# A change to a kernel

A Trainium2 kernel in raw Bass. Each change is traced through the code before it is run; then its result is given, and at the end why.

## The inputs

From the reference program:

~~~python
kernel_name = 'mk_adj_preln_d1_adj_r2_5e1ae0'
~~~

The reference program's inputs, by name, type and shape:

~~~text
x: float32 [32, 256, 512]
adj: float32 [32, 256, 256]
L0_gnn_n2e_q_w: float32 [512, 512]
L0_gnn_n2e_q_b: float32 [512]
L0_gnn_n2e_k_w: float32 [512, 512]
L0_gnn_n2e_k_b: float32 [512]
L0_gnn_n2e_v_w: float32 [512, 512]
L0_gnn_n2e_v_b: float32 [512]
L0_gnn_e2n_q_w: float32 [512, 512]
L0_gnn_e2n_q_b: float32 [512]
L0_gnn_e2n_k_w: float32 [512, 512]
L0_gnn_e2n_k_b: float32 [512]
L0_gnn_e2n_v_w: float32 [512, 512]
L0_gnn_e2n_v_b: float32 [512]
L0_gnn_norm1_g: float32 [512]
L0_gnn_norm1_b: float32 [512]
L0_gnn_norm2_g: float32 [512]
L0_gnn_norm2_b: float32 [512]
L0_gnn_norm3_g: float32 [512]
L0_gnn_norm3_b: float32 [512]
L0_gnn_ffn_w1: float32 [2048, 512]
L0_gnn_ffn_b1: float32 [2048]
L0_gnn_ffn_w2: float32 [512, 2048]
L0_gnn_ffn_b2: float32 [512]
~~~

## The kernel

This version passes the check below. Parts that the changes do not touch are left out, as marked.

~~~python
from contextlib import ExitStack
import concourse.bass as bass
from concourse import mybir
F32 = mybir.dt.float32
F32R = mybir.dt.float32r
BF16 = mybir.dt.bfloat16
ALU = mybir.AluOpType
ACT = mybir.ActivationFunctionType
AX_X = mybir.AxisListType.X
P = 128
B, N, D, H = 32, 256, 512, 8
HD = D // H
FF = 4 * D
DC = D // P
NT = N // P
PAIRS = H // 2
# ... lines 17 to 23 left out
GROUPS = 8
BN_S, BN_A = 6, 2
BLOCK = 32
ROW_STEP = 4 * D
QUAD = 4
QUADS = H // QUAD
SIDE_PIECES = [
    ([(2, 0), (2, 1), (3, 0)], [(3, 1), (4, 0)], [(4, 1)]),
# ... lines 32 to 37 stand in the diff
LAST_SPLITS = [([6, 7], [], []), ([], [], [])]
# ... lines 39 to 45 stand in the diff
    engine.sem_inc(passed, 1)
class FeedWeights:
    PARTS = 8
    HALVES = 2 * PARTS
    SIZE = FF
    ORDER = [0, 2, 4, 6, 8, 9, 10, 1, 3, 11, 5, 7, 12, 13, 14, 15]
    FIRST = 4
# ... lines 53 to 59 stand in the diff
        self.lo_ready = ctx.enter_context(nc.semaphore("feed_lo_ready"))
    def place(self, i):
# ... lines 62 to 64 left out
    def count(self, m):
        return self.ORDER.index(m) + 1
# ... lines 67 to 70 left out
    def source(self, m):
# ... lines 72 to 75 left out
        first = (n - DC) * 4 * P + (m % 2) * 2 * P
# ... lines 77 to 87 left out
class Half:
    def __init__(self, att, batch, par, pos, before=None, side=None, ahead=True, turn=None):
        self.att, self.batch, self.par, self.pos = att, batch, par, pos
        self.before, self.side, self.ahead, self.turn = before, side, ahead, turn
        self.head0 = pos * H
        self.slot = slot_of(att, batch)
        self.is_first = att == 1 and isinstance(batch, int) and batch == 0
        self.is_second = att == 1 and isinstance(batch, int) and batch == 1
        self.is_last = att == 2 and self.slot == 1
# ... lines 97 to 104 stand in the diff
        self.slot = slot_of(att, batch)
        if att == 1:
            self.index = max(2 * batch - 1, 0)
        else:
            self.index = 2 * B - 1 if batch == B - 1 else 2 * batch + 2
# ... lines 110 to 116 stand in the diff
        return "qk"[j // 4], 2 * (j % 2)
def first_half(k, par, before=True, side=True, ahead=True):
    return Half(1, k, par, 2 * k - 1,
                before=Half(2, k - 2, par, 2 * k - 2) if before else None,
                side=Side(2, k - 1, 1 - par) if side else None, ahead=ahead,
                turn=Side(1, k + 1, 1 - par) if k + 1 < B else None)
def second_half(k, par, side=True, ahead=True):
    return Half(2, k, par, 2 * k + 2,
                before=Half(1, k + 1, 1 - par, 2 * k + 1),
# ... lines 126 to 133 left out
class Rows:
    def __init__(self, nc, ctx):
        def sb(name, shape, dt=F32):
            return ctx.enter_context(nc.sbuf_tensor(name, shape, dt))
        def sem(name):
            return ctx.enter_context(nc.semaphore(name))
# ... lines 140 to 144 left out
        self.pe_again = nc.alloc_sbuf_tensor_at("pe_again", [P, NT, D], F32, offset=place + 4 * NT * D)
# ... lines 146 to 148 left out
        self.blocks = nc.alloc_sbuf_tensor_at("blocks", [P, DC, N], F32, offset=place)
        self.turned = nc.alloc_sbuf_tensor_at("turned", [P, 2, N], F32, offset=place + 4 * DC * N)
# ... lines 151 to 168 left out
        self.heads_ps = [ctx.enter_context(nc.psum_tensor(f"heads_ps{i}", [P, 512], F32)) for i in range(2)]
# ... lines 170 to 187 left out
        self.s_passed = {"sp": sem("rows_passed_sp"), "dve": sem("rows_passed_dve")}
# ... lines 189 to 220 left out
    def residual(self, pool, h, src):
        pool.wait_ge(self.s_rows, (h.pos + 1) * PAIRS)
        for t in range(NT):
            r = self.rows[h.slot][:, :, t * P:(t + 1) * P]
            pool.wait_ge(self.s_biased, NT * h.pos + t + 1)
            add = pool.tensor_tensor(r, r, src[:, t, :].rearrange("p (c n) -> p c n", c=PAIRS), ALU.add)
        add.then_inc(self.s_res, 1)
    def row_moments(self, dve, h):
# ... lines 229 to 236 left out
        dve.tensor_scalar(self.row_var[:, :], self.row_mv[:, :, 1], LN_EPS, None, ALU.add).then_inc(self.s_row_var, 1)
# ... lines 238 to 261 left out
    def store_node(self, sp, half, node_rows):
# ... lines 263 to 268 left out
        hold(sp, self.s_passed["sp"])
def attention_part(nc, x, adj, adj_t, w, columns, bv1_row, bv2_row, peeled_rows, node_rows, ff_columns, feed, late):
    with ExitStack() as ctx:
        def sb(name, shape, dt=F32):
            return ctx.enter_context(nc.sbuf_tensor(name, shape, dt))
        def ps(name):
            return ctx.enter_context(nc.psum_tensor(name, [P, 512], F32))
        def sem(name):
            return ctx.enter_context(nc.semaphore(name))
        taken = [0]
        def place(chunks, width):
            start = taken[0]
            taken[0] += chunks * width
            return feed.words(start, chunks * width).rearrange("p (c n) -> p c n", c=chunks)
        w_hi, w_lo = {}, {}
        for n in WEIGHTS:
            w_hi[n], w_lo[n] = place(DC, D), place(DC, D)
# ... lines 286 to 288 left out
        k_lo = {1: sb("k1_lo", [P, PAIRS, N], F32R), 2: late.qk[3]}
        pe_t_hi, pe_t_lo = [], []
        for i in range(2):
# ... lines 292 to 297 stand in the diff
        pe_again, blocks, turned, adj_raw = late.pe_again, late.blocks, late.turned, late.adj_raw
        mask = {a: sb(f"mask{a}", [P, NT, N], BF16) for a in (1, 2)}
        shared = (nc.sbuf_base + 31) // 32 * 32
        probs = sb("probs", [P, QUAD, NT, N])
        assert nc.sbuf_base == shared + 4 * QUAD * NT * N
        probs_t_hi = sb("probs_t_hi", [P, QUAD, NT, N], F32R)
        probs_t_lo = nc.alloc_sbuf_tensor_at("probs_t_lo", [P, QUAD, NT, N], F32R, offset=shared)
        late.rows[2] = sb("rows2", [P, PAIRS, NT * P])
        rows, heads_ps, inv_sums, ident, neg_half = late.rows, late.heads_ps, late.inv_sums, late.ident, late.neg_half
        bv_row = {a: sb(f"bv{a}_row", [P, D]) for a in (1, 2)}
        col = {n: sb(f"{n}_col", [P, DC]) for n in COLUMN_VECTORS}
# ... lines 309 to 312 left out
        bias_parts = sb("bias_parts", [P, 2 * DC])
        quad_ps = [ps(f"quad_ps{i}") for i in range(QUAD)]
        proj_ps = [ps(f"proj_ps{i}") for i in range(2)]
# ... lines 316 to 322 stand in the diff
        s_w_bias = sem("weight_bias_products")
        s_b_bcast = sem("bias_broadcast")
        s_consts = sem("constants_ready")
        s_biases = sem("biases_ready")
        s_x = sem("x_loaded")
# ... lines 328 to 342 left out
        s_group = sem("proj_group_done")
        s_hi = sem("proj_hi_ready")
        s_lo = sem("proj_lo_ready")
# ... lines 346 to 352 left out
        s_res, s_ln = late.s_res, late.s_ln
        s_ff_columns = sem("ff_columns_loaded")
        s_passed = {e: sem(f"passed_{e}") for e in ("sp", "pool", "dve")}
        edge_rows = nc.dram_tensor("edge_rows", [N, D], F32).ap()
# ... lines 357 to 362 stand in the diff
        def mask_number(att, batch):
            if att == 1:
                return 0 if isinstance(batch, int) and batch == 0 else 2 * batch - 1
            if isinstance(batch, int) and batch == B - 1:
                return 2 * B - 1
            return 2 * batch + 2
        def schedule(do_setup, do_project, do_half, do_drain):
# ... lines 370 to 377 stand in the diff
            end = second_half(B - 2, 0, side=False, ahead=False)
            end.side = Side(2, B - 1, 1)
            do_half(end)
            do_project(end.side)
            last = last_half(end)
# ... lines 383 to 388 stand in the diff
            def load_x(batch, par):
                hold(sp, s_passed["sp"])
                sp.dma_start(pe[par][:, :, :], x[bass.ds(batch * N, N), :].rearrange(
                    "(t p) d -> p t d", p=P)).then_inc(s_x, 16)
            def load_adj(att, batch):
                src = adj_t if att == 1 else adj
                hold(sp, s_passed["sp"])
                sp.dma_start(adj_raw[:, :, :], src[bass.ds(batch * N, N), :].rearrange(
                    "(t p) n -> p t n", p=P)).then_inc(s_adj, 16)
# ... lines 398 to 402 left out
            def load_blocks(side):
                if side.att == 1:
                    sp.wait_ge(s_pe_stored, (side.batch + 1) * 16)
                    src = peeled_rows[side.batch * N:(side.batch + 1) * N, :]
                else:
                    sp.wait_ge(s_edge_stored, side.batch * 16 * NT)
                    src = edge_rows[:, :]
# ... lines 410 to 422 left out
            def load_feed(*halves):
                for i in halves:
                    at = feed.place(i)[0]
                    if i >= 2:
                        sp.wait_ge(feed.lo_ready, max(i - 1, 1) + (i == 3))
# ... lines 428 to 456 stand in the diff
                    store_pe(2, 0)
            def half(h):
                if h.att == 2:
                    if not h.is_last:
                        sp.wait_ge(s_mask, mask_number(2, h.batch + 1))
                        hold(sp, s_passed["sp"])
# ... lines 463 to 471 left out
                    if h.ahead:
                        sp.wait_ge(s_res, h.before.pos + 1)
# ... lines 474 to 476 left out
                        sp.wait_ge(s_x, (h.batch + 3) * 16)
# ... lines 478 to 482 left out
                    if h.is_before_last:
                        load_z_blocks()
                    if h.is_last:
                        late.store_node(sp, h.before, node_rows)
                elif h.is_first:
# ... lines 488 to 493 stand in the diff
                    load_adj(1, 2)
                    sp.wait_ge(s_res, 1)
                    hold(sp, s_passed["sp"])
                    sp.wait_ge(s_pe_stored, 32)
                    hold(sp, s_passed["sp"])
                    load_x(2, 0)
                else:
# ... lines 501 to 508 left out
                    if h.is_last_edges:
                        sp.wait_ge(s_res, 2 * B - 4)
                        load_feed(0)
                        sp.wait_ge(s_b_lo, Side(2, B - 2, 0).turned + 2)
                        load_feed(1, 2)
                    late.store_node(sp, h.before, node_rows)
            def load_z_blocks():
                sp.wait_ge(feed.lo_ready, 2)
                hold(sp, s_passed["sp"])
                sp.wait_ge(s_mask, 2 * B)
# ... lines 519 to 528 left out
        def _(pool):
# ... lines 530 to 536 left out
            def setup():
                pool.memset(ident[:, :], 0.0).then_inc(s_consts, 1)
                pool.wait_ge(s_consts, 1)
                pool.affine_select(out=ident[:, :], in_=ident[:, :], compare_op=ALU.not_equal, fill=1.0,
                                   base=0, pattern=[[-1, P]], channel_multiplier=1).then_inc(s_consts, 1)
# ... lines 542 to 549 left out
            def bias_ahead(h):
                if h.att == 2:
                    pool.wait_ge(s_pe_again, (h.batch + 1) * 16)
# ... lines 553 to 558 stand in the diff
            def split_turned(side):
                hi, lo = (pe_t_hi[side.par], pe_t_lo[side.par]) if side.att == 1 else (edge_t_hi, edge_t_lo)
                if side.att == 1:
                    pool.wait_ge(s_group, Side(2, side.batch - 2, side.par).first + 4)
                else:
                    pool.wait_ge(s_group, Side(2, side.batch - 1, side.par).first + GROUPS)
                for j in range(2):
                    raw = blocks[:, 0:2, :] if j else turned[:, :, :]
                    s = (slice(None), slice(2 * j, 2 * j + 2), slice(None))
                    pool.wait_ge(s_turned, side.turned + j + 1)
                    pool.tensor_copy(hi[s], raw).then_inc(s_b_hi, 1)
                    pool.wait_ge(s_b_hi, side.turned + j + 1)
                    pool.tensor_tensor(lo[s], raw, hi[s].bitcast(F32), ALU.subtract).then_inc(s_b_lo, 1)
# ... lines 572 to 604 left out
        def _(pe_eng):
            mm, tr = pe_eng.matmul, pe_eng.transpose
# ... lines 607 to 610 left out
            def side_piece(side, j, c):
                m, bank = side.first + j, proj_ps[j % 2]
                last = None
                if j < 2:
# ... lines 615 to 623 left out
                    for t in range(NT):
                        src = pe[side.par][:, t, chunk * P:(chunk + 1) * P] if side.att == 1 else \
# ... lines 626 to 630 left out
                if c == 0:
                    at_least(pe_eng, s_hi, m - 1)
                    at_least(pe_eng, s_lo, m - 1)
                    if side.by_pe and j in ((4, 5) if side.late else (2, 3)):
                        pe_eng.wait_ge(s_t_hi, side.turned + j % 2 + 1)
                        pe_eng.wait_ge(s_t_lo, side.turned + j % 2 + 1)
                if j < 6:
# ... lines 638 to 642 left out
                    for d in range(DC):
                        if c == 0 and d % 2 == 0 and j == (2 if side.att == 1 else 4) and not side.by_pe:
                            pe_eng.wait_ge(s_b_hi, side.turned + d // 2 + 1)
                            pe_eng.wait_ge(s_b_lo, side.turned + d // 2 + 1)
                        if side.by_pe and (j, c, d) == (4 if side.late else 2, 0, 2):
                            pe_eng.wait_ge(s_t_hi, side.turned + 2)
                            pe_eng.wait_ge(s_t_lo, side.turned + 2)
# ... lines 650 to 660 left out
            def scores(h, p):
                if p == 0:
                    first = Side(h.att, h.batch, h.par).first
                    pe_eng.wait_ge(s_hi, first + 6)
                    pe_eng.wait_ge(s_lo, first + 6)
# ... lines 666 to 682 left out
            def weigh_values(h, p):
                if p == 0:
                    first = Side(h.att, h.batch, h.par).first
                    pe_eng.wait_ge(s_hi, first + GROUPS)
                    pe_eng.wait_ge(s_lo, first + GROUPS)
                at_least(pe_eng, s_rows, h.pos * PAIRS + p - 1)
                for a in range(2):
# ... lines 690 to 692 left out
                    out = heads_ps[p % 2][:, a * N:(a + 1) * N]
                    for j in range(NT):
                        v = v_both[h.slot][:, j, u, :]
# ... lines 696 to 717 stand in the diff
                side = Side(1, 0, 0)
                for what, n in SETUP_ORDER:
                    if what == "g":
                        if n in (2, 3, 6):
                            pe_eng.wait_ge(s_w_hi, {2: 2, 3: 4, 6: 6}[n])
# ... lines 723 to 735 stand in the diff
                    for j, c in h.pieces[q][place]:
                        side_piece(h.side, j, c)
            def half(h):
                for q in range(QUADS):
                    scores(h, 2 * q)
                    scores(h, 2 * q + 1)
# ... lines 742 to 754 stand in the diff
            def drain(h):
                pass
            schedule(setup, project, half, drain)
        @block.scalar
        def _(act):
            def project_hi(side, j):
                m, bank = side.first + j, proj_ps[j % 2]
                if j < 2:
                    act.wait_ge(s_turn_ps, side.turned + j + 1)
# ... lines 764 to 768 left out
                if j < 6:
                    kind, pair0 = side.projection(j)
                    for c in range(2):
                        src, ch = bank[:, c * N:(c + 1) * N], pair0 + c
# ... lines 773 to 776 left out
                else:
                    t = j - 6
                    act.activation(v_parts(side.slot, t, 0), bank[:, :].rearrange("p (c a d) -> p c a d", c=PAIRS, a=2),
                                   ACT.Copy).then_inc(s_hi, 1)
# ... lines 781 to 788 left out
            def probs_hi(h, u):
                act.wait_ge(s_probs_t, h.head0 + u + 1)
                at_least(act, s_pv, h.head0 + u - u % QUAD)
                act.activation(probs_t_hi[:, u % QUAD, :, :].rearrange("p t n -> p (t n)"), quad_ps[u % QUAD][:, :],
                               ACT.Copy).then_inc(s_pt_hi, 1)
            def x_relu(batch, par):
                act.wait_ge(s_x_shift, batch + 1)
                for t in range(NT):
                    last = act.activation(pe[par][:, t, :], pe[par][:, t, :], ACT.Relu,
                                          bias=x_shift[:, t:t + 1], scale=x_rstd[:, t:t + 1])
# ... lines 799 to 830 stand in the diff
                    for j in h.splits[q][place]:
                        project_hi(h.side, j)
            def half(h):
                for q in range(QUADS):
                    if q == 0 and h.before is not None:
                        late.heads_across(act, h.before, PAIRS - 1)
# ... lines 837 to 844 left out
                    for u in range(q * QUAD, (q + 1) * QUAD):
                        probs_hi(h, u)
# ... lines 847 to 854 stand in the diff
                    if h.is_before_last and q in feed.AT_QUADS_END:
                        for i in feed.AT_QUADS_END[q]:
# ... lines 857 to 864 left out
        def _(dve):
            def project_lo(side, j):
                m, bank = side.first + j, proj_ps[j % 2]
                if j < 2:
                    dve.wait_ge(s_t_hi, side.turned + j + 1)
                    hi, lo = (pe_t_hi[side.par], pe_t_lo[side.par]) if side.att == 1 else (edge_t_hi, edge_t_lo)
                    s = (slice(None), slice(2 * j, 2 * j + 2), slice(None))
                    dve.tensor_tensor(lo[s].rearrange("p c n -> p (c n)"), bank[:, :],
                                      hi[s].rearrange("p c n -> p (c n)").bitcast(F32), ALU.subtract).then_inc(s_t_lo, 1)
                    return
                dve.wait_ge(s_hi, m + 1)
                if j < 6:
                    kind, pair0 = side.projection(j)
                    for c in range(2):
                        src, ch = bank[:, c * N:(c + 1) * N], pair0 + c
# ... lines 880 to 883 left out
                    last.then_inc(s_lo, 1)
                else:
                    t = j - 6
                    dve.tensor_tensor(v_parts(side.slot, t, 1), bank[:, :].rearrange("p (c a d) -> p c a d", c=PAIRS, a=2),
                                      v_parts(side.slot, t, 0).bitcast(F32), ALU.subtract).then_inc(s_lo, 1)
# ... lines 889 to 898 left out
            def probs_lo(h, u):
                dve.wait_ge(s_pt_hi, h.head0 + u + 1)
                dve.tensor_tensor(probs_t_lo[:, u % QUAD, :, :].rearrange("p t n -> p (t n)"), quad_ps[u % QUAD][:, :],
                                  probs_t_hi[:, u % QUAD, :, :].rearrange("p t n -> p (t n)").bitcast(F32),
                                  ALU.subtract).then_inc(s_pt_lo, 1)
# ... lines 904 to 907 left out
            def x_moments(batch, par):
                dve.wait_ge(s_x, (batch + 1) * 16)
# ... lines 910 to 916 left out
                dve.tensor_scalar(x_var[:, :], x_mv[:, :, 1], LN_EPS, None, ALU.add).then_inc(s_x_var, 1)
# ... lines 918 to 921 left out
            def turn_blocks(side):
                dve.wait_ge(s_blocks, (side.turned // 2 + 1) * 16 * (P // BLOCK))
                for j in range(2):
                    out = blocks[:, 0:2, :] if j else turned[:, :, :]
                    if j:
                        dve.wait_ge(s_turned, side.turned + 1)
# ... lines 928 to 973 stand in the diff
                m, at = feed.ORDER[i], feed.place(i)[0]
                dve.wait_ge(feed.hi_ready, i + 1)
# ... lines 976 to 990 stand in the diff
                    for j in h.splits[q][place]:
                        project_lo(h.side, j)
            def half(h):
                for q in range(QUADS):
# ... lines 995 to 1010 left out
                    for u in range(q * QUAD, (q + 1) * QUAD):
                        probs_lo(h, u)
                        if u % QUAD < 2 and ended is not None:
                            if u == QUAD and h.att == 2 and not h.is_last:
                                dve.wait_ge(s_pe_again, (h.batch + 1) * 16)
                            late.head_rows(dve, ended, (2 * q - 2 + u % QUAD) % PAIRS)
# ... lines 1017 to 1024 stand in the diff
                        for i in feed.AT_QUADS_END[q]:
# ... lines 1026 to 1032 left out
def feed_forward_part(nc, x, node_rows, feed, late, row_vectors, out):
    with ExitStack() as ctx:
        def sb(name, shape, dt=F32):
            return ctx.enter_context(nc.sbuf_tensor(name, shape, dt))
        def ps(name):
            return ctx.enter_context(nc.psum_tensor(name, [P, 512], F32))
        def sem(name):
            return ctx.enter_context(nc.semaphore(name))
# ... lines 1041 to 1055 left out
        f_passed = {e: sem(f"ff_passed_{e}") for e in ("sp", "dve")}
# ... lines 1057 to 1080 left out
        def schedule(do_setup, do_pass, loop):
# ... lines 1082 to 1084 left out
            with loop(1, PASSES // 2 - 1) as i:
                do_pass(2 * i, 0, i)
# ... lines 1087 to 1092 stand in the diff
            def load(dst, src, r, s):
                hold(sp, f_passed["sp"])
                sp.dma_start(dst[:, :, :], src[bass.ds(r * ROWS, ROWS), :].rearrange(
                    "(t p) d -> p t d", p=P)).then_inc(s, 16)
            def load_blocks(r):
                hold(sp, f_passed["sp"])
# ... lines 1099 to 1103 left out
            def load_feed(i):
                at = feed.place(i)[0]
# ... lines 1106 to 1108 left out
                sp.dma_start(feed_stage[at - 2], feed.source(feed.ORDER[i])).then_inc(feed.staged[at], 16)
            def setup():
# ... lines 1111 to 1114 left out
                for dst, src in zip((gain2, bias2, gain3, bias3, b2_row), row_vectors):
                    sp.dma_start(dst[:, :], src.to_broadcast([P, D])).then_inc(f_vec, 16)
            def do_pass(r, par, i, last=False):
                if not last:
# ... lines 1119 to 1129 left out
                    if isinstance(r, int) and r == 0:
                        for i in range(feed.FIRST + 5, feed.HALVES):
                            load_feed(i)
                        sp.wait_ge(feed.lo_ready, feed.HALVES)
# ... lines 1134 to 1145 left out
        def _(pool):
            def setup():
                pool.memset(neg_half2[:, :], -0.5).then_inc(f_const, 1)
                pool.wait_ge(f_vec, 16 * 5)
                pool.tensor_tensor(bias2[:, :], bias2[:, :], b2_row[:, :], ALU.add).then_inc(f_b2, 1)
# ... lines 1151 to 1163 left out
            def do_pass(r, par, i, last=False):
# ... lines 1165 to 1172 left out
                for t in range(RT):
                    pool.tensor_tensor(xr[par][:, t, :], xr[par][:, t, :], bias3[:, :], ALU.add).then_inc(f_x_bias, 1)
# ... lines 1175 to 1177 left out
                for t in range(RT):
                    pool.wait_ge(f_node_step, r * RT + t + 1)
                    pool.tensor_tensor(z[par][:, t, :], z[par][:, t, :], bias2[:, :], ALU.add).then_inc(f_node, 1)
# ... lines 1181 to 1186 left out
        def _(pe_eng):
            mm, tr = pe_eng.matmul, pe_eng.transpose
# ... lines 1189 to 1238 left out
        def _(act):
            def feed_hi(i):
                at, loads = feed.place(i)
                act.wait_ge(feed.staged[at], 16 * loads)
# ... lines 1243 to 1260 left out
        def _(dve):
# ... lines 1262 to 1265 left out
            def feed_lo(i):
                m, at = feed.ORDER[i], feed.place(i)[0]
                dve.wait_ge(feed.hi_ready, i + 1)
                dve.tensor_tensor(feed.half(m, 1), feed_stage[at - 2].rearrange("p t d -> p (t d)"),
                                  feed.half(m, 0).bitcast(F32), ALU.subtract).then_inc(feed.lo_ready, 1)
# ... lines 1271 to 1290 left out
            def spread(r):
# ... lines 1292 to 1296 left out
                dve.tensor_scalar(var[:, :], mv[:, :, 1], LN_EPS, None, ALU.add).then_inc(f_var, 1)
            def normalise(r, par):
                dve.wait_ge(f_rstd, r + 1)
                for t in range(RT):
                    dve.tensor_scalar(z[par][:, t, :], z[par][:, t, :], mv[:, t, 0:1], rstd[:, t:t + 1],
                                      ALU.subtract, ALU.mult).then_inc(f_norm, 1)
# ... lines 1303 to 1338 left out
        feed = FeedWeights(nc, ctx, w1, w2)
        late = Rows(nc, ctx)
# ... lines 1341 to 1377 left out
~~~

## The check

Each version is built for the chip and then run in the instruction-level simulator with its race detector on. The run must end, and the outputs must be finite and agree with the reference within bounds. A version can fail by a data race, a semaphore race, a deadlock, NaN or inf, wrong values, a read of memory that it has not written, or a refusal by the build. The simulator fills memory that was never written with NaN and refuses most reads of bytes that still belong to an earlier tile. The race detector takes semaphore waits and drains, with what follows from them, as order. Queue order serves between TensorE's matmuls and transposes, except in the row-tile case below; on another engine it does not order a compute instruction's write after an earlier compute instruction's read, whatever the distance. It also counts as data races, when nothing orders them, two engines on one PSUM bank and 32-partition quadrant, reads included; two matmuls from different row tiles of one tiling mode into one bank and quadrant; and two Pool instructions in which different Q7 cores both read or both write the same 16 partitions, the cores being counted from each operand's start partition. A wait on an engine's compute instruction covers its earlier compute instructions. Most reads of SBUF or PSUM bytes last written under another tensor's name are refused, padding included.

## Change 1, to the kernel above

~~~diff
--- before.py
+++ after.py
@@ -32,6 +32,10 @@
     ([(5, 0), (5, 1), (6, 0)], [(6, 1), (7, 0), (7, 1)], []),
 ]
 SIDE_SPLITS = [([2], [3], [4]), ([5], [6, 7], [])]
+SECOND_PIECES = [([(2, 0), (2, 1), (3, 0)], [(3, 1)], []), ([], [], [])]
+SECOND_SPLITS = [([2], [3], []), ([], [], [])]
+FIRST_EDGES_PIECES = [(j, c) for j in (0, 1, 4, 5, 6, 7) for c in range(2)]
+FIRST_EDGES_SPLITS = [0, 1, 4, 5, 6, 7]
 END_PIECES = [([(2, 0), (2, 1), (3, 0)], [(3, 1)], []), ([], [(0, 0), (0, 1), (1, 0), (1, 1)], [])]
 END_SPLITS = [([2], [3], []), ([], [0, 1], [])]
 LAST_PIECES = [([(6, 1), (7, 0), (7, 1)], [], []), ([], [], [])]
@@ -39,7 +43,11 @@
 BETWEEN_PIECES, BETWEEN_SPLITS = [(4, 0), (4, 1), (5, 0), (5, 1), (6, 0)], [4, 5]
 TURNS = [(0, 0), (0, 1), (1, 0), (1, 1)]
 SETUP_ORDER = [("w", 0), ("w", 1), ("g", 0), ("g", 1), ("w", 2), ("w", 3), ("g", 2), ("w", 4), ("g", 3), ("w", 5),
-               ("g", 4), ("w", 6), ("g", 5), ("w", 7), ("g", 6), ("w", 8), ("g", 7), ("w", 9), ("w", 10), ("w", 11)]
+               ("g", 4), ("g", 5), ("g", 6), ("g", 7)]
+SETUP_WEIGHTS = 6
+WEIGHTS_AT_QUADS = {0: 6, 1: 7}
+WEIGHTS_MID, WEIGHTS_END = (8, 9), (10, 11)
+W_PLACES = 6
 COLUMN_VECTORS = ["n2e_q_b", "n2e_k_b", "e2n_q_b", "e2n_k_b", "norm1_g", "norm1_b"]
 WEIGHTS = ["n2e_q_w", "n2e_k_w", "n2e_v_w", "e2n_q_w", "e2n_k_w", "e2n_v_w"]
 def hold(engine, passed):
@@ -53,7 +61,9 @@
     AT_QUADS_EDGES = {0: (0,), 1: (1, 2)}
     AT_QUADS_END = {1: (3,)}
     def __init__(self, nc, ctx, w1, w2):
+        self.base = (nc.sbuf_base + 31) // 32 * 32
         self.region = ctx.enter_context(nc.sbuf_tensor("matrices", [P, 2 * self.PARTS * self.SIZE], F32R))
+        assert nc.sbuf_base == self.base + 8 * self.PARTS * self.SIZE
         self.w1_dram, self.w2_dram = w1, w2
         self.staged = [ctx.enter_context(nc.semaphore(f"feed_staged{i}")) for i in range(4)]
         self.hi_ready = ctx.enter_context(nc.semaphore("feed_hi_ready"))
@@ -97,8 +107,10 @@
         self.own_turn = self.is_first or (att == 2 and batch == 0)
         self.is_before_last = att == 2 and batch == B - 2
         self.is_last_edges = att == 1 and batch == B - 1
-        self.pieces = END_PIECES if self.is_before_last else LAST_PIECES if self.is_last else SIDE_PIECES
-        self.splits = END_SPLITS if self.is_before_last else LAST_SPLITS if self.is_last else SIDE_SPLITS
+        self.pieces = END_PIECES if self.is_before_last else LAST_PIECES if self.is_last else \
+            SECOND_PIECES if self.is_second else SIDE_PIECES
+        self.splits = END_SPLITS if self.is_before_last else LAST_SPLITS if self.is_last else \
+            SECOND_SPLITS if self.is_second else SIDE_SPLITS
 class Side:
     def __init__(self, att, batch, par):
         self.att, self.batch, self.par = att, batch, par
@@ -110,7 +122,7 @@
         self.first = (GROUPS - 2) * self.index - 2
         self.by_pe = self.index < 4 or self.index == 2 * B - 1
         self.turned = 2 * min(self.index, 4) if self.by_pe else 2 * (self.index - 4)
-        self.late = self.index == 2 * B - 1
+        self.late = self.index in (2, 2 * B - 1)
     def projection(self, j):
         if self.att == 1:
             return "qk"[j % 2], 2 * ((j - 2) // 2)
@@ -292,6 +304,8 @@
             pe_t_hi.append(place(DC, N))
             pe_t_lo.append(place(DC, N))
         edge_t_hi, edge_t_lo = place(DC, N), place(DC, N)
+        w_extra = [nc.alloc_sbuf_tensor_at(f"w_extra{i}", [P, NT, D], F32, offset=feed.base + 4 * (taken[0] + i * NT * D))
+                   for i in range(2)]
         v_both = {1: sb("v1", [P, NT, H, P], F32R),
                   2: place(NT, H * P).rearrange("p t (h n) -> p t h n", h=H)}
         pe = late.pe
@@ -316,7 +330,7 @@
         feed_stage = [pe[0][:, :, :].rearrange("p t d -> p (t d)"), blocks[:, :, :].rearrange("p c n -> p (c n)")]
         s_columns = sem("columns_loaded")
         s_bv = sem("value_biases_loaded")
-        s_stage = [sem(f"weights_staged{i}") for i in range(2)]
+        s_stage = [sem(f"weights_staged{i}") for i in range(W_PLACES)]
         s_w_hi = sem("weights_hi")
         s_w_lo = sem("weights_lo")
         s_w_scaled = sem("weights_scaled")
@@ -357,6 +371,11 @@
         HALVES = 2 * len(WEIGHTS)
         CH = DC // 2
         stage = [rows[a][:, :, :].rearrange("p (c a) n -> p c (a n)", c=CH) for a in (1, 2)]
+        stage += [pe_again[:, :, :], blocks[:, :, :].rearrange("p (c a) n -> p c (a n)", c=CH)]
+        stage += [w_extra[i][:, :, :] for i in range(2)]
+        b_across = turned[:, :, :].rearrange("p c n -> p (c n)")
+        def w_place(n):
+            return (n, 1) if n < W_PLACES else (2 + (n - W_PLACES) % 4, 2 + (n - W_PLACES) // 4)
         def v_parts(slot, t, lo):
             quarters = v_both[slot][:, t, :, :].rearrange("p h n -> p (h n)").rearrange("p (c x d) -> p c x d", x=4, d=HD)
             return quarters[:, :, 1:3, :] if lo else quarters[:, :, 0::3, :]
@@ -370,8 +389,9 @@
             do_setup()
             start = Half(1, 0, 0, 0, side=Side(1, 1, 1), ahead=False)
             do_half(start)
-            do_half(Half(1, 1, 1, 1, before=start, ahead=False))
-            do_project(Side(2, 0, 0))
+            second = Half(1, 1, 1, 1, before=start, side=Side(2, 0, 0), ahead=False)
+            do_half(second)
+            do_project(second.side)
             for k in range(B - 2):
                 do_half(second_half(k, k % 2, ahead=k + 3 < B))
                 do_half(first_half(k + 2, k % 2, ahead=k + 3 < B))
@@ -383,6 +403,7 @@
             last.side = end.side
             do_half(last)
             do_drain(last)
+        print("SBUF base/top", nc.sbuf_base, nc.sbuf_top)
         block = ctx.enter_context(nc.Block())
         @block.sync
         def _(sp):
@@ -428,29 +449,32 @@
                         hold(sp, s_passed["sp"])
                     sp.dma_start(feed_stage[at].rearrange("p (t d) -> p t d", t=2), feed.source(feed.ORDER[i]))\
                         .then_inc(feed.staged[at], 16)
+            def load_weights(*halves):
+                for n in halves:
+                    at = w_place(n)[0]
+                    if n >= W_PLACES:
+                        sp.wait_ge(s_w_lo, n - 4 + 1)
+                        hold(sp, s_passed["sp"])
+                    src = w[WEIGHTS[n // 2]].rearrange("(c p) o -> p c o", p=P)
+                    sp.dma_start(stage[at], src[:, CH * (n % 2):CH * (n % 2) + CH, :]).then_inc(s_stage[at], 16)
             def setup():
                 load_x(0, 0)
+                load_weights(0, 1, 2)
                 for n in COLUMN_VECTORS:
                     sp.dma_start(col[n][:, :], columns[n]).then_inc(s_columns, 16)
-                for n in range(HALVES):
-                    if n >= 2:
-                        sp.wait_ge(s_w_hi, n - 1)
-                        hold(sp, s_passed["sp"])
-                        sp.wait_ge(s_w_lo, n - 1)
-                        hold(sp, s_passed["sp"])
-                    src = w[WEIGHTS[n // 2]].rearrange("(c p) o -> p c o", p=P)
-                    sp.dma_start(stage[n % 2], src[:, CH * (n % 2):CH * (n % 2) + CH, :]).then_inc(s_stage[n % 2], 16)
-                    if n == 5:
-                        sp.wait_ge(s_x, 16)
-                        load_x(1, 1)
-                        load_adj(1, 0)
-                        for a, src in ((1, bv1_row), (2, bv2_row)):
-                            sp.dma_start(bv_row[a][:, :], src.to_broadcast([P, D])).then_inc(s_bv, 16)
+                load_weights(3, 4, 5)
+                sp.wait_ge(s_x, 16)
+                load_x(1, 1)
+                load_adj(1, 0)
+                for a, src in ((1, bv1_row), (2, bv2_row)):
+                    sp.dma_start(bv_row[a][:, :], src.to_broadcast([P, D])).then_inc(s_bv, 16)
                 for dst, src in zip((late.gain2_c, late.bias2_c, late.b1_c), ff_columns):
                     sp.dma_start(dst[:, :], src).then_inc(s_ff_columns, 16)
+                load_weights(6, 7)
                 sp.wait_ge(s_mask, 1)
                 load_adj(1, 1)
                 store_pe(0, 0)
+                load_weights(8, 9)
                 store_pe(1, 1)
             def project(side):
                 if side.batch == 0:
@@ -488,6 +512,7 @@
                     sp.wait_ge(s_mask, 2)
                     hold(sp, s_passed["sp"])
                     load_adj(2, 0)
+                    load_weights(10, 11)
                 elif h.is_second:
                     sp.wait_ge(s_mask, 3)
                     hold(sp, s_passed["sp"])
@@ -553,6 +578,10 @@
                 else:
                     pool.wait_ge(s_pe_stored, max(h.batch + 1, 2) * 16)
                     pool.wait_ge(s_max, h.head0 + 1)
+                if h.is_first:
+                    pool.wait_ge(s_bv, 32)
+                if h.att == 2 and h.batch == 0:
+                    pool.wait_ge(s_biases, 2)
                 src = pe_again if h.att == 2 else pe[h.par]
                 for t in range(NT):
                     pool.tensor_tensor(src[:, t, :], src[:, t, :], bv_row[h.att][:, :], ALU.add).then_inc(s_biased, 1)
@@ -696,22 +725,25 @@
                         mm(out, v, probs_t_hi[:, u % QUAD, j, :], start=j == 0, stop=False)
                         last = mm(out, v, probs_t_lo[:, u % QUAD, j, :], start=False, stop=j == NT - 1)
                     last.then_inc(s_pv, 1)
-            def bias_product(n):
-                pe_eng.wait_ge(s_stage[n % 2], 16 * (n // 2 + 1))
-                raw = stage[n % 2]
-                if n < HALVES - 2:
+            def bias_product(side, n):
+                at, loads = w_place(n)
+                pe_eng.wait_ge(s_stage[at], 16 * loads)
+                raw = stage[at]
+                if n in WEIGHTS_MID:
                     pe_eng.wait_ge(s_columns, 16 * len(COLUMN_VECTORS))
+                    pe_eng.wait_ge(s_lo, side.first + 3)
                     for o in range(DC):
                         for c in range(CH):
                             d = CH * (n % 2) + c
-                            last = mm(quad_ps[n % 2][:, o:o + 1], raw[:, c, o * P:(o + 1) * P],
+                            last = mm(proj_ps[0][:, (n % 2) * DC + o:(n % 2) * DC + o + 1], raw[:, c, o * P:(o + 1) * P],
                                       col["norm1_b"][:, d:d + 1], start=c == 0, stop=c == CH - 1)
                 else:
                     pe_eng.wait_ge(s_b_bcast, 1)
+                    pe_eng.wait_ge(s_lo, side.first + 4)
                     for c in range(CH):
                         d = CH * (n % 2) + c
-                        last = mm(heads_ps[0][:, :], probs[:, 0, :, :].rearrange("p t n -> p (t n)")[:, d * P:(d + 1) * P],
-                                  raw[:, c, :], start=d == 0, stop=d == DC - 1)
+                        last = mm(proj_ps[1][:, :], b_across[:, d * P:(d + 1) * P], raw[:, c, :],
+                                  start=d == 0, stop=d == DC - 1)
                 last.then_inc(s_w_bias, 1)
             def setup():
                 pe_eng.wait_ge(s_consts, 2)
@@ -723,13 +755,13 @@
                             pe_eng.wait_ge(s_w_lo, {2: 2, 3: 4, 6: 6}[n])
                         side_piece(side, n, 0)
                         side_piece(side, n, 1)
-                    elif n >= HALVES - 4:
-                        bias_product(n)
-                pe_eng.wait_ge(s_w_hi, HALVES)
-                pe_eng.wait_ge(s_w_lo, HALVES)
-                pe_eng.wait_ge(s_biases, 2)
             def project(side):
-                for j, c in BETWEEN_PIECES if side.late else [(j, c) for j in range(GROUPS) for c in range(2)]:
+                if side.batch == 0:
+                    pe_eng.wait_ge(s_biases, 2)
+                for j, c in FIRST_EDGES_PIECES if side.batch == 0 else BETWEEN_PIECES:
+                    if side.batch == 0 and c == 0 and j in (4, 6):
+                        pe_eng.wait_ge(s_w_hi, {4: 10, 6: 12}[j])
+                        pe_eng.wait_ge(s_w_lo, {4: 10, 6: 12}[j])
                     side_piece(side, j, c)
             def side_pieces(h, q, place):
                 if h.side is not None:
@@ -742,13 +774,22 @@
                     if q == 0 and h.own_turn:
                         for j, c in TURNS:
                             side_piece(h.side, j, c)
+                    if h.is_second and q == 0:
+                        pe_eng.wait_ge(s_w_hi, 8)
+                        pe_eng.wait_ge(s_w_lo, 8)
                     side_pieces(h, q, 0)
+                    if h.is_second and q == 1:
+                        for n in WEIGHTS_MID:
+                            bias_product(h.side, n)
                     for u in range(q * QUAD, (q + 1) * QUAD):
                         transpose_probs(h, u)
                     if q or h.before is not None:
                         late.transpose_heads(pe_eng, h if q else h.before, (2 * q - 2) % PAIRS)
                         late.transpose_heads(pe_eng, h if q else h.before, (2 * q - 1) % PAIRS)
                     side_pieces(h, q, 1)
+                    if h.is_second and q == 1:
+                        for n in WEIGHTS_END:
+                            bias_product(h.side, n)
                     weigh_values(h, 2 * q)
                     side_pieces(h, q, 2)
                     weigh_values(h, 2 * q + 1)
@@ -799,32 +840,35 @@
                 last.then_inc(s_pe, 1)
             def weight_hi(n):
                 name = WEIGHTS[n // 2]
+                at, loads = w_place(n)
                 if n < HALVES - 4:
-                    act.wait_ge(s_stage[n % 2], 16 * (n // 2 + 1))
+                    act.wait_ge(s_stage[at], 16 * loads)
                 else:
                     act.wait_ge(s_w_scaled, n - (HALVES - 4) + 1)
-                act.activation(w_hi[name][:, CH * (n % 2):CH * (n % 2) + CH, :], stage[n % 2], ACT.Copy)\
+                act.activation(w_hi[name][:, CH * (n % 2):CH * (n % 2) + CH, :], stage[at], ACT.Copy)\
                     .then_inc(s_w_hi, 1)
             def setup():
-                act.wait_ge(s_columns, 16 * len(COLUMN_VECTORS))
                 for what, n in SETUP_ORDER:
                     if what == "w":
                         weight_hi(n)
                         if n == 0:
                             x_relu(0, 0)
-                        elif n == 7:
+                        elif n == 5:
                             x_relu(1, 1)
                     else:
+                        if n == 2:
+                            act.wait_ge(s_columns, 16 * len(COLUMN_VECTORS))
                         project_hi(Side(1, 0, 0), n)
-                act.wait_ge(s_biases, 2)
             def feed_hi(i):
                 at, loads = feed.place(i)
                 act.wait_ge(feed.staged[at], 16 * loads)
                 act.activation(feed.half(feed.ORDER[i], 0), feed_stage[at], ACT.Copy).then_inc(feed.hi_ready, 1)
             def project(side):
-                for j in BETWEEN_SPLITS if side.late else range(GROUPS):
+                if side.batch == 0:
+                    act.wait_ge(s_biases, 2)
+                for j in FIRST_EDGES_SPLITS if side.batch == 0 else BETWEEN_SPLITS:
                     project_hi(side, j)
-                    if side.batch == 0 and j == 3:
+                    if side.batch == 0 and j == 5:
                         x_relu(2, 0)
             def side_splits(h, q, place):
                 if h.side is not None:
@@ -847,8 +891,16 @@
                     if q == 0 and h.att == 1 and h.ahead:
                         x_relu(h.batch + 1, 1 - h.par)
                     side_splits(h, q, 1)
+                    if h.is_second and q == 1:
+                        for n in WEIGHTS_MID:
+                            weight_hi(n)
                     late.heads_across(act, h, 2 * q)
                     side_splits(h, q, 2)
+                    if h.is_first:
+                        weight_hi(WEIGHTS_AT_QUADS[q])
+                    if h.is_second and q == 1:
+                        for n in WEIGHTS_END:
+                            weight_hi(n)
                     if h.is_last and q == 0:
                         for c in range(DC):
                             late.z_raw(act, 0, c)
@@ -928,46 +980,48 @@
                     dve.transpose(out.rearrange("p c n -> p (c n)"),
                                   blocks[:, 2 * j:2 * j + 2, :].rearrange("p c n -> p (c n)")).then_inc(s_turned, 1)
             def weight_lo(n):
-                name = WEIGHTS[n // 2]
+                name, (at, loads) = WEIGHTS[n // 2], w_place(n)
                 if n >= HALVES - 4:
                     k = n - (HALVES - 4)
-                    dve.wait_ge(s_stage[n % 2], 16 * (n // 2 + 1))
+                    dve.wait_ge(s_stage[at], 16 * loads)
                     dve.wait_ge(s_w_bias, k + 1)
                     for c in range(CH):
                         d = CH * (n % 2) + c
-                        last = dve.tensor_scalar(stage[n % 2][:, c, :], stage[n % 2][:, c, :],
+                        last = dve.tensor_scalar(stage[at][:, c, :], stage[at][:, c, :],
                                                  col["norm1_g"][:, d:d + 1], None, ALU.mult)
                     last.then_inc(s_w_scaled, 1)
                 dve.wait_ge(s_w_hi, n + 1)
                 s = (slice(None), slice(CH * (n % 2), CH * (n % 2) + CH), slice(None))
-                dve.tensor_tensor(w_lo[name][s], stage[n % 2], w_hi[name][s].bitcast(F32), ALU.subtract)\
+                dve.tensor_tensor(w_lo[name][s], stage[at], w_hi[name][s].bitcast(F32), ALU.subtract)\
                     .then_inc(s_w_lo, 1)
             def setup():
-                dve.wait_ge(s_columns, 16 * len(COLUMN_VECTORS))
                 x_moments(0, 0)
                 x_shifts(0)
-                for c in range(DC):
-                    last = dve.tensor_copy(probs[:, 0, :, :].rearrange("p t n -> p (t n)")[:, c * P:(c + 1) * P],
-                                           col["norm1_b"][:, c:c + 1].to_broadcast([P, P]))
-                last.then_inc(s_b_bcast, 1)
                 for what, n in SETUP_ORDER:
                     if what == "w":
                         weight_lo(n)
-                        if n == 6:
+                        if n == 5:
                             dve.wait_ge(s_pe, 1)
                             x_moments(1, 1)
                             x_shifts(1)
                     else:
+                        if n == 2:
+                            dve.wait_ge(s_columns, 16 * len(COLUMN_VECTORS))
                         project_lo(Side(1, 0, 0), n)
-                dve.tensor_copy(bias_parts[:, 0:DC], quad_ps[0][:, 0:DC]).then_inc(s_biases, 1)
+                for c in range(DC):
+                    last = dve.tensor_copy(b_across[:, c * P:(c + 1) * P], col["norm1_b"][:, c:c + 1].to_broadcast([P, P]))
+                last.then_inc(s_b_bcast, 1)
+            def biases():
+                dve.wait_ge(s_w_bias, 4)
+                dve.tensor_copy(bias_parts[:, 0:DC], proj_ps[0][:, 0:DC]).then_inc(s_biases, 1)
                 dve.wait_ge(s_biases, 1)
-                dve.tensor_tensor(bias_parts[:, DC:2 * DC], quad_ps[1][:, 0:DC], bias_parts[:, 0:DC], ALU.add)\
+                dve.tensor_tensor(bias_parts[:, DC:2 * DC], proj_ps[0][:, DC:2 * DC], bias_parts[:, 0:DC], ALU.add)\
                     .then_inc(s_b_bcast, 1)
                 dve.wait_ge(s_b_bcast, 2)
                 dve.tensor_tensor(col["e2n_k_b"][:, :], col["e2n_k_b"][:, :], bias_parts[:, DC:2 * DC], ALU.add)\
                     .then_inc(s_b_bcast, 1)
                 dve.wait_ge(s_bv, 32)
-                dve.tensor_tensor(bv_row[2][:, :], heads_ps[0][:, :], bv_row[2][:, :], ALU.add).then_inc(s_b_bcast, 1)
+                dve.tensor_tensor(bv_row[2][:, :], proj_ps[1][:, :], bv_row[2][:, :], ALU.add).then_inc(s_b_bcast, 1)
                 dve.wait_ge(s_b_bcast, 4)
                 dve.tensor_copy(bias_parts[:, 0:1], neg_half[:, 0:1]).then_inc(s_biases, 1)
             def feed_lo(i):
@@ -976,15 +1030,15 @@
                 dve.tensor_tensor(feed.half(m, 1), feed_stage[at], feed.half(m, 0).bitcast(F32), ALU.subtract)\
                     .then_inc(feed.lo_ready, 1)
             def project(side):
-                for j in BETWEEN_SPLITS if side.late else range(GROUPS):
+                for j in FIRST_EDGES_SPLITS if side.batch == 0 else BETWEEN_SPLITS:
                     project_lo(side, j)
-                    if side.late:
+                    if side.batch == B - 1:
                         dve.wait_ge(feed.lo_ready, feed.FIRST)
                         for c in (0, 1) if j == BETWEEN_SPLITS[0] else (2, 3):
                             late.z_turn(dve, 0, c)
                     if side.batch == 0 and j == 1:
                         x_moments(2, 0)
-                    if side.batch == 0 and j == 2:
+                    if side.batch == 0 and j == 4:
                         x_shifts(2)
             def side_splits(h, q, place):
                 if h.side is not None:
@@ -1017,8 +1071,17 @@
                     side_splits(h, q, 1)
                     if q == 0 and h.before is not None:
                         late.row_moments(dve, h.before)
+                    if h.is_second and q == 1:
+                        for n in WEIGHTS_MID:
+                            weight_lo(n)
                     side_splits(h, q, 2)
                     late.heads_sum(dve, h, 2 * q)
+                    if h.is_first:
+                        weight_lo(WEIGHTS_AT_QUADS[q])
+                    if h.is_second and q == 1:
+                        for n in WEIGHTS_END:
+                            weight_lo(n)
+                        biases()
                     if q == QUADS - 1 and h.att == 2 and h.turn is not None:
                         turn_blocks(h.turn)
                     if h.is_before_last and q in feed.AT_QUADS_END:
@@ -1087,6 +1150,7 @@
                 do_pass(2 * i + 1, 1, i)
             do_pass(PASSES - 2, 0, PASSES // 2 - 1)
             do_pass(PASSES - 1, 1, PASSES // 2 - 1, last=True)
+        print("SBUF base/top", nc.sbuf_base, nc.sbuf_top)
         block = ctx.enter_context(nc.Block())
         @block.sync
         def _(sp):
~~~

### Trace

1. The hunks in order.
 - Tables: `SECOND_PIECES`, `SECOND_SPLITS`, `FIRST_EDGES_*` are new. `SETUP_ORDER` keeps weights 0..5. Weights 6, 7 move to the first half, 8..11 to the second.
 - `feed.base`, plus an assert on its size.
 - `Half` picks the new tables for `is_second`; `Side.late` now also holds for index 2.
 - `w_extra0/1` are laid inside `matrices`; `s_stage` grows from 2 to 6 semaphores.
 - `stage` gains `pe_again`, `blocks` and `w_extra`; `b_across` is `turned`; `w_place` is new.
 - `schedule` gives the second half `side=Side(2,0,0)`; a print is added twice.
 - SP: `load_weights` replaces the load loop.
 - Pool: waits on `s_bv` and `s_biases` in `bias_ahead`.
 - PE: `bias_product` writes `proj_ps[0]` and `proj_ps[1]`; waits leave setup and enter `project` and `half`.
 - ACT and DVE: `weight_hi`/`weight_lo` move, `biases()` is split from setup, and `project` uses new orders.

2. Does `w_extra` stay in bounds, and what does it share? Region words are 2*8*2048 = 32768. Visible places: weights 6*2*4*512 = 24576, `pe_t` 4*1024 = 4096, edges 2*1024 = 2048, which makes 30720. `w_extra` takes 2*1024 words, up to 32768 exactly. The next `place(NT, H * P)` for `v_both[2]` takes the same 2048 words (lines 286 to 288 are left out, but the total fills the region, so nothing else fits). The assert compares 8*8*2048 = 131072 bytes with 4*32768, which agrees. So `w_extra` is `v_both[2]`, and ownership in time has to be traced.

3. Place reuse. `w_place`: n=0..5 get places 0..5, load 1; 6,7,8,9 get places 2,3,4,5, load 2; 10,11 get places 2,3, load 3. Reload n waits `s_w_lo >= n - 3`: n=6 waits 3, so weight 2 is done in place 2; n=8 waits 5, so weight 4 is done in place 4; n=11 waits 8, so weight 7 is done in place 3. `weight_lo` waits `s_w_hi >= n + 1`, so the ACT read is covered too. Each semaphore has one load in flight: 16, 32, 48 match `16 * loads`. The DMA page warns about two DMAs in flight on one semaphore; that does not arise here.

4. Who takes these bytes next? `v_both[2]` is written by ACT and DVE at j=6, 7 of `project(Side(2,0,0))`. ACT's `project` begins with `act.wait_ge(s_biases, 2)`, whose last increment comes from DVE after `weight_lo(11)`, and that wait covers DVE's earlier instructions. PE's reads of raw 8 and 9 end before `s_w_bias`, on which DVE waited. The j=6, 7 writes fill quarters 0, 3 (hi) and 1, 2 (lo) under `matrices`, so no read meets the `w_extra` name.

5. `pe_again` holds weights 2, 6, 10; when is it next loaded? That load is in lines left out. On SP, `project` for batch 0 calls `store_pe(2, 0)`, which stores batch 2 and needs `x_relu(2, 0)`, on ACT after the `s_biases` wait. `store_pe` itself is not printed. If it waits for the relu, anything SP issues in the second-attention half follows weight 10. `blocks` is loaded for sides with index of at least 4, later still.

6. Does `turned` overlap `pe_again`? Both offsets are written from `place`, and lines 146 to 148 are left out. In the passing schedule `turn_blocks` writes `turned` at the last quad of an attention-2 half whose residual reads `pe_again` afterwards. That speaks for disjoint bytes; the printed lines do not show it outright.

7. Bias products, by hand. `Side(2,0,0)`: index 2, first 10, turned 4. Quad 0 runs j=2 and 3, m=12 and 13, on banks 0 and 1. At q=1, `s_lo >= 13` means j=2 is split, and `>= 14` j=3; DVE's split waits `s_hi`, so ACT has left the bank too. n=8 writes columns 0..3 of `proj_ps[0]`, n=9 columns 4..7. Each column is a start-then-accumulate pair, closed before the next start. The PSUM page says a start clears the bank's bits and not its data, so finished columns survive. `biases()` adds 0:4 and 4:8. n=10, 11 accumulate one group of four in `proj_ps[1]`. DVE reads both banks after `s_w_bias >= 4`; PE next writes them in `project`, after `s_biases >= 2`. No bank collision.

8. Operands: `raw[:, c, ...]` is F32 [P,128] or [P,512]; `b_across` is [P,512], written by DVE under `turned`, with `s_b_bcast >= 1` before PE reads. `pe_again` is [P,2,512], and `blocks` rearranges to the same shape. Legal.

9. Could the new waits form a cycle? In the first half, DVE reaches `weight_lo(6)` after `heads_sum(0)`, ACT `weight_hi(6)` after `heads_across(0)`; both need PE's pair 0 and, for the side splits before them, its groups up to j=4. Load 6 was issued in SP's setup. PE's `s_w_lo >= 8` at quad 0 of the second half needs first-half work only. At q=1, the mid products precede `transpose_probs` and wait on loads 8 and 9 (setup), columns, and `s_lo` 13 from quad 0. DVE's `weight_lo(8)` waits `s_w_bias` 1, then `s_w_hi` 9, which ACT gives after `s_w_scaled` 1. The end products wait on loads 10, 11, issued by SP in the first half after `s_w_lo` 7 and 8; then `weigh_values` runs, `heads_sum` follows, and `weight_lo(10)` comes after. `weigh_values(h, 3)` wants `s_rows` 6, from head rows in the probabilities loop, earlier on DVE. No cycle.

10. Late order for index 2. PE runs j=0,1,4,5,6,7 in `project`. j=0 takes bank 0 after `s_biases` 2. j=4 waits `s_t_hi` and `s_t_lo` at 5, so the turned bank is read; j=5 waits for 6. j=6 has m=16 and wants 15, which j=4 gave. Counts end at first+8 = 18 groups less two turns: values up to 18 agree with `first + GROUPS`. DVE no longer tests `side.late` for feed work but `side.batch == B - 1`, so batch 0 skips `z_turn`. Other uses of `late` may lie in left-out lines.

11. Removed waits. `s_columns` on ACT and DVE moves to before j=2, the first group with a column bias; DVE uses `norm1_g` later, and PE waits for itself. Pool reads `bv_row[1]` after `s_bv` 32 and the updated `bv_row[2]` after `s_biases` 2. `e2n_k_b` is read at j=4, 5, after ACT's wait. e2n_k and e2n_v weights wait for 10 and 12 at j=4 and 6; q weights for 8.

12. DVE order inside `biases()`: every read of a fresh result has its wait (`s_biases` 1, `s_b_bcast` 2, 4). The final overwrite of `bias_parts[:, 0:1]` follows the completed reader.

13. Weighing: no printed line shows a race, a cycle or a stale name. The riskiest new access is weight storage inside `v_both[2]`, closed by `act.wait_ge(s_biases, 2)` in `project`. The left-out load of `pe_again` and the layout of `turned` remain a small doubt; a race there would be the first failure. The forecast is that it passes.

Verdict before the run: it passes the check (chance of passing: 75 in 100).

### Result

The version failed with a data race.

~~~text
RaceCondition: Single-core race (core 0)
WRITE(matrices) without proper synchronization with prior op WRITE(w_extra0_60) that updates weights_staged4 to 32, but this WRITE only waited on weights_staged4 >= 16. The prior op is SDMA packets on HWDGE queue of SP (qSPDynamicHW) engines 0,1,2,3,4,5,6,7,8,9,10,11,12,13,14,15 (#24 on engine 0).
Prior Instruction I-104 :  SP DMACopy out=[dt.float32@w_extra0_60_set:[[1024, 128], [512, 2], [1, 512]]] in=[dt.float32@e2n_k_w_set:[[512, 128], [65536, 2], [1, 512]]] queue=qSPDynamicHW mode=Copy oob_is_err=True cce_op=AluOpType.bypass single_packet=False ant_dge_precooked=True  update:S[weights_staged4]+=16
Current Instruction I-22339 : ACT Activation wait:S[proj_group_done]>=5 out=[dt.float32r@matrices_set+30720:[[32768, 128], [256, 4], [192, 2], [1, 64]]] in=[dt.float32@proj_ps0_set:[[512, 128], [1, 512]], 0, 1, 0] func=ActivationFunctionType.Copy  update:S[proj_hi_ready]++1
~~~

## Trying a fix

ACT, waiting `proj_group_done` >= 5, writes `matrices` from word 30720: m = 4, which is j=6 of `Side(1, 0, 0)` (first = -2). The chunk belongs to `v_both[2]`, so batch 0 of attention 1 also uses slot 2. The earlier DMA fills `w_extra0` with `e2n_k_w`, weight 8, raising `weights_staged4` to 32; ACT is ordered only behind weight 4's 16. The added `load_weights(8, 9)` in setup sets this off: it waits for `s_w_lo` 5 and 6, not for the first half, whose `weigh_values` needs these values. Both loads must follow that half's eight heads, `s_pv` >= H, which also covers the value writes. Moving them into SP's first half gives this order; weight 9 in `w_extra1` had the same slip. Weights 4 and 5 are consumed before group 6.

~~~diff
--- before.py
+++ after.py
@@ -475,5 +475,4 @@
                 load_adj(1, 1)
                 store_pe(0, 0)
-                load_weights(8, 9)
                 store_pe(1, 1)
             def project(side):
@@ -514,4 +513,6 @@
                     load_adj(2, 0)
                     load_weights(10, 11)
+                    sp.wait_ge(s_pv, H)
+                    load_weights(8, 9)
                 elif h.is_second:
                     sp.wait_ge(s_mask, 3)
~~~

PE raises `s_pv` to 8 only after its last read of the first half's values, so weights 8 and 9 no longer meet them. PE first needs them at quad 1 of the second half, and the first half needs neither, so no cycle appears. Places 4 and 5 still count 16, then 32. The next values wait for `s_biases` 2. The risk left is a hidden second fault around `turned` and `pe_again`, whose layout is partly left out; a pass is likelier. Chance of passing: 76 in 100.

The patched version passed the check.

The run confirms the order after `s_pv` 8; the patched version was not run on a chip. The patch cures the fault and keeps the six places. It gives up issuing loads 8 and 9 during setup: they now follow the first half's heads and loads 10 and 11. Staging weights 8 and 9 in bytes free at that time would need no such wait.

## Why change 1 failed

The rule comes from the code and the message: a write by an SP DMA and another engine's write to the same bytes need an ordering wait. The wait in `load_weights` says only that the previous staged weight has been read. It says nothing of V being written there since, or read by the first half's `weigh_values`.

Before the change only `rows` staged the attention weights, so none of their loads touched V's bytes.

A chip is exposed too: by the code, either V or the raw weight can be overwritten.

The trace in hindsight. Step 2 saw that `w_extra` is `v_both[2]`, but step 4 asked only "Who takes these bytes next?" and named `Side(2,0,0)`, treating slot 2 as belonging to att 2 alone. Setup's own V write was never tested. Step 4's "so no read meets the `w_extra` name" fails with it: if weight 8 lands after that V write, the first half's `weigh_values` reads bytes last written as `w_extra0`.

The code indexes by `side.slot`, and `self.is_last = att == 2 and self.slot == 1` shows that slot and att can differ. Although the body of `slot_of` is not printed, the schedule shows that att 1 must use both slots. In the first half, `SIDE_PIECES` puts `(6, 0)`, `(6, 1)`, `(7, 0)`, `(7, 1)` of `Side(1, 1, 1)` before that half's last `weigh_values`. The two att-1 batches therefore need different slots, so one of them has slot 2 and writes it before `Side(2, 0, 0)` does.

Step 3 closed each reload once the old weight was split. It did not ask what had taken the bytes between load 1 and load 2 of places 4 and 5. Step 13's `act.wait_ge(s_biases, 2)` guards only the later V write.

To carry over. When staging is laid over a buffer reused by slot, list every writer and reader of that slot, setup included, and check each reload against them as well as against the previous staged load.
